# A change to a kernel

A Trainium2 kernel in raw Bass. Each change is traced through the code before it is run; then its result is given, and at the end why.

## The inputs

From the reference program:

~~~python
kernel_name = 'mk_adj_preln_d1_adj_r2_5f6166'
_drawn_inputs = setup_inputs
def setup_inputs(seed: int=0):
    np.random.seed(seed)
    _w = jnp.asarray
    def _rec_inputs():
        import jax
        import jax.numpy as jnp
        _gk = jax.random.key(seed)
        x = 7.22e-05 + 1 * jax.random.normal(jax.random.fold_in(_gk, 1), (64, 128, 1024), jnp.float32)
        _a = jax.random.bernoulli(jax.random.fold_in(_gk, 2), 0.03125, (128, 128))
        _a = jnp.logical_or(_a, jnp.swapaxes(_a, -1, -2))
        _a = jnp.logical_or(_a, jnp.eye(128, dtype=bool))
        _af = _a.astype(jnp.float32)
        _af = _af * jax.random.uniform(jax.random.fold_in(_gk, 3), (128, 128), jnp.float32, 0.05, 0.27663)
        adj = _af
        return (x, adj)
    x, adj = _rec_inputs()
    def _L0_gnn_setup():
        import jax, jax.numpy as jnp
        import numpy as np
        N, B, T = (1024, 16, 128)
        key = jax.random.key(seed)
        k1, k2, k3, k4 = jax.random.split(key, 4)
        x = jax.random.normal(k1, (B, T, N), dtype=jnp.float32)
        weight = jax.random.normal(k2, (T, T), dtype=jnp.float32) * (1.0 / np.sqrt(T))
        bias = jax.random.normal(k3, (T,), dtype=jnp.float32) * 0.01
        u = jax.random.uniform(k4, (N * N, 2), dtype=jnp.float32, minval=1e-06, maxval=1.0 - 1e-06)
        gumbel = -jnp.log(-jnp.log(u))
        return {'x': x, 'weight': weight, 'bias': bias, 'gumbel': gumbel}
    _L0_gnn_all = _L0_gnn_setup()
    _L0_gnn_in = {k: v for k, v in _L0_gnn_all.items() if k in ('bias', 'gumbel')}
    del _L0_gnn_all
    return {'x': x, 'adj': adj, 'L0_gnn_bias': _L0_gnn_in['bias'], 'L0_gnn_gumbel': _L0_gnn_in['gumbel']}
def setup_inputs(seed=0):
    import zlib
    import numpy as np
    out = dict(_drawn_inputs(seed))
    spreads = {}
    factors = {'L0_gnn_bias': 6.683, 'L0_gnn_gumbel': 5.902}
    for name, (base, spread) in spreads.items():
        noise = np.random.default_rng([zlib.crc32(name.encode()), seed]).standard_normal(out[name].shape)
        drawn = base * np.exp(spread * noise) if base else spread * noise
        out[name] = jnp.asarray(drawn.astype(out[name].dtype))
    for name, factor in factors.items():
        out[name] = (out[name] * factor).astype(out[name].dtype)
    return out
~~~

## The kernel

This version passes the check below. Parts that the changes do not touch are left out, as marked.

~~~python
from contextlib import ExitStack
import concourse.bass as bass
from concourse import mybir
ALU = mybir.AluOpType
ACT = mybir.ActivationFunctionType
AX_X = mybir.AxisListType.X
F32 = mybir.dt.float32
F16 = mybir.dt.float16
BF16 = mybir.dt.bfloat16
P = 128
BODY1 = 16
KEPT = (0, 8)
KEEP_AFTER = (4, 15)
POOL_SUMS = (0, 3, 6, 8, 12)
VECTOR_SUMS = (10, 12, 14)
NORM_GROUPS = ((0, 2), (2, 2), (4, 4), (8, 4), (12, 2), (14, 2))
BODY = 8
RESIDENT = 0
GUMBEL_SLOTS = 7
GUMBEL_AFTER = (1, 5, 9, 13)
EPS = 1e-5
NORM_MIN = 1e-12
TINY = 1e-30
COMMON_SCALE = 0.125
W_SCALE = 1024.0
Y_SCALE = 256.0
A_SCALE = 2.0 ** 14
Q_MIN = 1e-6
def gnn_kernel(nc, x, adj, bias, gumbel, out):
    B, T, N = x.shape
    C = N // P
    H = 512
    TRIPS1, TRIPS = B // BODY1, B // BODY
    NG, HS = len(NORM_GROUPS), 8
    PAIRS = BODY // 2
    HC = C // 2
    NP, NT, NK = len(POOL_SUMS), BODY1 - len(POOL_SUMS), len(KEPT)
    TENSOR_SUMS = tuple(j for j in range(BODY1) if j not in POOL_SUMS)
# ... lines 39 to 41 left out
    with ExitStack() as ctx:
        def sb(name, shape, dt=F32):
            return ctx.enter_context(nc.sbuf_tensor(name, shape, dt))
        def sem(name):
            return ctx.enter_context(nc.semaphore(name))
# ... lines 47 to 54 left out
        ident = sb("ident", [P, P])
# ... lines 56 to 69 left out
        minus_one = sb("minus_one", [P, 4])
        neg_half = sb("neg_half", [P, C])
        neg_quarter = sb("neg_quarter", [P, C])
        rstd = sb("rstd", [P, B])
        nbias = sb("nbias", [P, B])
        norm2 = sb("norm2", [P, C])
        rnorm = sb("rnorm", [P, C])
        degree = sb("degree", [P, C])
        degree_min = sb("degree_min", [P, C])
        has_deg = sb("has_deg", [P, C])
        q_raw = sb("q_raw", [P, C])
        qf = sb("qf", [P, C])
        row_count = sb("row_count", [P, C])
        alone = sb("alone", [P, C])
        col2 = sb("col2", [P, 2])
        top = sb("top", [1, 2])
        top_b = sb("top_b", [P, 2])
        k0 = sb("k0", [P, 2])
        w_count = sb("w_count", [P, 2])
        q_top = sb("q_top", [P, 1])
        q_inv = sb("q_inv", [P, 1])
        kappa = sb("kappa", [P, 1])
        w_out = sb("w_out", [P, 1])
        w_abs = obuf[:, 2, 0:P]
        adjm = xring[:, 0:4, :].bitcast(BF16).rearrange("p a (b n) -> p (a b) n", b=2)
        nmask = xring[:, 4:8, :].bitcast(BF16).rearrange("p a (b n) -> p (a b) n", b=2)
        S, sq, xn = (hring[:, k, :] for k in (0, 1, 3))
        x1 = ([xring[:, k, :] for k in range(8)] + [ybuf[:, k, :] for k in range(7)] + [obuf[:, 0, :]])
        gum7 = a16[:, :, :, :, :].bitcast(F32).rearrange("p k m c n -> p (k m c n)").rearrange(
            "p (r n) -> p r n", r=GUMBEL_SLOTS)
        gum = [gum7[:, k, :] for k in range(GUMBEL_SLOTS)] + [
            obuf[:, 2:4, :].rearrange("p a n -> p (a n)")]
        g0, g1 = ([g.rearrange("p (d g) -> p g d", g=2)[:, k, :] for g in gum] for k in (0, 1))
        margin = g0
        h1 = [hring[:, k, :] for k in range(4)] + [zbuf[:, k, :] for k in (1, 2, 3)] + [obuf[:, 1, :]]
        acc = zbuf[:, 0, :]
        def tile16(half, mat, k, dt=F16):
            return a16[:, half, mat, 2 * k:2 * k + 2, :].bitcast(dt).rearrange("p c n -> p (c n)")
        masked = [tile16(e // 4, 5 + e // 2 % 2, e % 2) for e in range(C)]
        adjt = [tile16(e // 4, 1 + e // 2 % 2, e % 2, BF16) for e in range(C)]
        masked_t = [tile16(0, 0, k) for k in (0, 1)]
        square_t = [a16[:, 0, m, :, :].bitcast(F32).rearrange("p c n -> p (c n)") for m in (3, 4)]
        rows_hi, rows_lo = xring[:, 4:8, :], xring[:, 0:4, :]
        spare = hring[:, 3:5, :].rearrange("p a (b n) -> p (a b) n", b=2)
        x_first = {j: obuf[:, j, :] for j in (1, 2, 3)}
        z = zbuf[:, :, :].rearrange("p a (b n) -> p (a b) n", b=2)
        y16 = ybuf[:, :, :].bitcast(F16).rearrange("p a n -> p (a n)").rearrange(
            "p (q k u n) -> p q k u n", q=2, k=2, u=7)
        h32 = hring[:, 2, :]
        h16 = [hring[:, k, :].bitcast(F16).rearrange("p (k n) -> p k n", k=2) for k in (0, 1)]
        o = [[obuf[:, 2 * q + b, :] for b in (0, 1)] for q in (0, 1)]
        ps = ctx.enter_context(nc.psum_tensor("ps", [P, 8, H], F32))
        pair = [ps[:, 2 * k:2 * k + 2, :].rearrange("p a n -> p (a n)") for k in range(4)]
        ps_avg = pair[0]
        ps_xw1 = pair[1]
        ps_w = ps[:, 7, :]
        ps_norm = ps[:, 6, 0:C]
        ps_bc = pair[1]
        ps_sim = [pair[2], pair[0]]
        ps_sym = [pair[1], pair[3], pair[2], pair[0]]
        ps_com = [pair[1], pair[0]]
        ps_adjt = pair[2]
        ps_top = [ps[:, 6, :], ps[:, 0, :]]
        ps_q = pair[2]
        ps_a, ps_b, ps_d = ([ps[:, 3 * q + k, :] for q in (0, 1)] for k in range(3))
        ps_xw2 = pair[3]
        s_consts = sem("consts_loaded")
        s_x1 = [sem(f"x1_loaded{j}") for j in range(BODY1)]
        s_gum = [sem(f"gumbel_loaded{k}") for k in range(C)]
        s_x2 = [sem(f"x2_loaded{j}") for j in range(BODY)]
        s_store = [sem(f"stored{k}") for k in range(4)]
        s_ident = sem("ident_built")
        s_wabs = sem("w_abs_ready")
        s_wsum = sem("w_sums_ready")
        s_w = sem("w_unit_ready")
        s_wchain = sem("w_chain")
        s_bn = sem("bn_stats_done")
        s_bnseen = sem("bn_stats_seen")
        s_mom = sem("moments_ready")
        s_pchain = sem("pool_chain")
        s_norm = sem("norms_ready")
        s_h = sem("h_ready")
        s_hpe = sem("h_summed_by_tensor")
        s_hpool = sem("h_summed_by_pool")
        s_xw1 = sem("xw1_ready")
# ... lines 155 to 168 left out
        s_com = sem("common_ready")
        s_alone = sem("alone_ready")
        s_edge = sem("lonely_loops_dropped")
        s_adjtp = sem("adj_transposed")
        s_adjt = sem("adj_transposed_in_sbuf")
        s_m = sem("masked_count_ready")
        s_mt = sem("masked_count_transposed_ready")
        s_deg = sem("degree_ready")
        s_degmin = sem("degree_bounded")
        s_qraw = sem("q_raw_ready")
        s_q = sem("q_ready")
        s_qrow = sem("q_row_in_psum")
        s_colmax = sem("column_maxima_ready")
        s_topT = sem("maxima_transposed")
        s_top = sem("top_ready")
        s_topb = sem("top_broadcast")
        s_cnt = sem("top_count_read")
        s_k0 = sem("k0_ready")
        s_kap = sem("kappa_chain")
        s_wout = sem("w_out_ready")
        s_e = sem("root_ready")
        s_a32 = sem("a32_ready")
        s_t = sem("t_ready")
        s_t3 = sem("t3_ready")
        s_ahi = sem("a_high_ready")
        s_alo = sem("a_low_ready")
        s_xf = [sem(f"x_first_loaded{j}") for j in (1, 2, 3)]
        s_h32 = sem("h32_ready")
        s_hhi = sem("h_high_ready")
        s_hlo = sem("h_low_ready")
        s_xw2 = sem("xw2_ready")
        s_z = sem("z_ready")
        s_zs = sem("z_sums_ready")
        s_yhi = sem("y_high_ready")
        s_y = sem("y_ready")
        s_mm = sem("product_ready")
        s_v = sem("partial_sum_read")
        s_c = sem("block_read")
        s_out = sem("out_ready")
        block = ctx.enter_context(nc.Block())
        def norm_group(j):
            return [a + n > j for a, n in NORM_GROUPS].index(True)
        CHUNKS = [c + HC * k for c in range(HC) for k in (0, 1)]
        LO, HI = slice(0, H), slice(H, N)
        GROUPS = ((0, 2), (2, 1), (3, 2), (5, 2))
        MADE = (0, 3, 2, 4, 5, 1, 6)
# ... lines 215 to 222 left out
            def load1(i, j):
                sp.wait_ge(s_h, BODY1 * (i - 1) + j + 1)
                sp.dma_start(x1[j], x[BODY1 * i + j]).then_inc(s_x1[j], 16)
            def load_gumbel(c):
                sp.dma_start(gum[c], gumbel_rows[c]).then_inc(s_gum[c], 16)
# ... lines 228 to 246 left out
            def store_and_reload(i, j, more):
                sp.wait_ge(s_out, BODY * i + j + 1)
                sp.dma_start(out[BODY * i + j], o[j // 2 % 2][j % 2]).then_inc(s_store[j % 4], 16)
                if more:
                    sp.dma_start(xring[:, j, :], x[BODY * (i + 1) + j]).then_inc(s_x2[j], 16)
# ... lines 252 to 259 left out
        def _(pool):
            nc.gpsimd.memset(neg_half[:], -0.5).then_inc(s_pchain, 1)
            nc.gpsimd.memset(eps[:], EPS).then_inc(s_pchain, 1)
            nc.gpsimd.memset(minus_one[:], -1.0).then_inc(s_pchain, 1)
            nc.gpsimd.memset(acc, 0.0).then_inc(s_pchain, 1)
            nc.gpsimd.memset(ones[:], 1.0).then_inc(s_pchain, 1)
            nc.gpsimd.memset(neg_quarter[:], -0.25).then_inc(s_pchain, 1)
            pool.wait_ge(s_pchain, 6)
            nc.gpsimd.affine_select(out=ident[:], in_=ones[:], compare_op=ALU.is_equal, fill=0.0, base=0,
                                    pattern=[[-1, P]], channel_multiplier=1).then_inc(s_ident, 1)
            pool.wait_ge(s_ident, 1)
            nc.gpsimd.tensor_copy(ident16[:], ident[:]).then_inc(s_ident, 1)
            def norms(i, g):
                i, g = i + g // NG, g % NG
                a, n = NORM_GROUPS[g]
                done = 6 + 3 * (NG * i + g)
                pool.wait_ge(s_mom, BODY1 * i + a + n)
                nc.gpsimd.tensor_tensor(var_eps[:, 0:n], moments[:, a:a + n, 1], eps[:, 0:n],
                                        ALU.add).then_inc(s_pchain, 1)
                nc.gpsimd.tensor_tensor(neg_mean[:, 0:n], moments[:, a:a + n, 0], minus_one[:, 0:n],
                                        ALU.mult).then_inc(s_pchain, 1)
                pool.wait_ge(s_pchain, done + 2)
                r = rstd[:, bass.ds(BODY1 * i + a, n)]
                nc.gpsimd.tensor_tensor(r, var_eps[:, 0:n], neg_half[:, 0:n], ALU.pow).then_inc(s_pchain, 1)
                pool.wait_ge(s_pchain, done + 3)
                nc.gpsimd.tensor_tensor(nbias[:, bass.ds(BODY1 * i + a, n)], neg_mean[:, 0:n], r,
                                        ALU.mult).then_inc(s_norm, 1)
                pool.wait_ge(s_norm, NG * (i + 1) + g + 1)
            def add(i, j):
                k = POOL_SUMS.index(j)
                pool.wait_ge(s_h, BODY1 * i + j + 1)
                pool.wait_ge(s_hpool, NP * (i + 1) + k)
                nc.gpsimd.tensor_tensor(acc, acc, h1[j % HS], ALU.add).then_inc(s_hpool, 1)
            pool.sem_inc(s_hpool, NP)
            pool.sem_inc(s_norm, NG)
            def sums(i, more, except_for=()):
                for g, (a, n) in enumerate(NORM_GROUPS):
                    if more or g + 1 < NG:
                        norms(i, g + 1)
                    for j in range(a, a + n):
                        if j in POOL_SUMS and j not in except_for:
                            add(i, j)
            norms(0, 0)
            with pool.Fori(0, TRIPS1 - 1) as i:
                sums(i, True)
            sums(TRIPS1 - 1, False, VECTOR_SUMS)
            pool.wait_ge(s_n2s, 1)
            nc.gpsimd.tensor_tensor(rnorm[:], norm2[:], neg_half[:], ALU.pow).then_inc(s_rn, 1)
            def z_sums(r):
                pool.wait_ge(s_z, 2 * r + 2)
                pool.wait_ge(s_y, 4 * r + 4)
                nc.gpsimd.tensor_tensor(z[:, 4, :], z[:, 0, :], z[:, 3, :], ALU.add).then_inc(s_zs, 1)
                pool.wait_ge(s_zs, 4 * r + 1)
                nc.gpsimd.tensor_tensor(z[:, 5, :], z[:, 4, :], z[:, 1, :], ALU.subtract).then_inc(s_zs, 1)
                nc.gpsimd.tensor_tensor(z[:, 6, :], z[:, 1, :], z[:, 0, :], ALU.subtract).then_inc(s_zs, 1)
                pool.wait_ge(s_zs, 4 * r + 2)
                nc.gpsimd.tensor_tensor(z[:, 7, :], z[:, 2, :], z[:, 5, :], ALU.subtract).then_inc(s_zs, 1)
            def roots(n, a, b):
                pool.wait_ge(s_degmin, 2 * n + 2)
                nc.gpsimd.tensor_tensor(q_raw[:, a:b], degree_min[:, a:b], neg_quarter[:, a:b],
                                        ALU.pow).then_inc(s_qraw, 1)
            pool.wait_ge(s_cnt, 1)
            nc.gpsimd.tensor_tensor(k0[:, 1:2], k0[:, 0:1], neg_half[:, 0:1], ALU.pow).then_inc(s_k0, 1)
            z_sums(0)
            roots(0, 0, 6)
            z_sums(1)
            roots(1, 6, C)
            pool.wait_ge(s_a32, C)
            pool.wait_ge(s_t, 1)
            nc.gpsimd.tensor_tensor(rows_hi[:, :, HI], rows_lo[:, :, HI], rows_hi[:, :, HI],
                                    ALU.subtract).then_inc(s_t3, 1)
            with pool.Fori(2, TRIPS * PAIRS) as r:
                z_sums(r)
        @block.scalar
        def _(act):
            def relu1(i, j):
                act.wait_ge(s_norm, NG * (i + 1) + norm_group(j) + 1)
                last = (j + BODY1 - HS) % BODY1
                trip = i + 1 if j >= HS else i
                if last in POOL_SUMS:
                    act.wait_ge(s_hpool, NP * trip + POOL_SUMS.index(last) + 1)
                else:
                    act.wait_ge(s_hpe, NT * trip + TENSOR_SUMS.index(last) + 1)
                t = BODY1 * i + j
                nc.scalar.activation(h1[j % HS], x1[j], ACT.Relu, bias=nbias[:, bass.ds(t, 1)],
                                     scale=rstd[:, bass.ds(t, 1)]).then_inc(s_h, 1)
            def keep(n):
                act.wait_ge(s_xw1, n + 1)
                nc.scalar.activation(xw_res[:, bass.ds(n, 1), :].rearrange("p a n -> p (a n)"),
                                     ps_xw1, ACT.Copy).then_inc(s_xw1used, 1)
            act.wait_ge(s_wchain, 5)
            nc.scalar.activation(w_unit[:], w_inv[:], ACT.Copy).then_inc(s_w, 1)
            act.sem_inc(s_xw1used, 1)
            with act.Fori(0, TRIPS1) as i:
                for j in range(BODY1):
                    relu1(i, j)
                    if j in KEEP_AFTER:
                        keep(NK * i + KEEP_AFTER.index(j))
            for half, m in enumerate((LO, HI)):
                act.wait_ge(s_S, half + 1)
                nc.scalar.activation(sq[:, m], S[:, m], ACT.Square, scale=1.0 / B).then_inc(s_sq, 1)
            for c in range(0, C, 2):
                act.wait_ge(s_sym, c + 1)
                nc.scalar.activation(nmask[:, c, :], ps_sym[c % 4], ACT.Sign,
                                     accum_out=row_count[:, c:c + 1]).then_inc(s_mask[0], 1)
            def relu2(i, q, b):
# ... lines 366 to 380 left out
                bias, scale = nbias[:, bass.ds(t, 1)], rstd[:, bass.ds(t, 1)]
                nc.scalar.activation(h32, src, ACT.Relu, bias=bias, scale=scale).then_inc(s_h32, 1)
                nc.scalar.activation(h16[b][:, 0, :], src, ACT.Relu, bias=bias, scale=scale).then_inc(s_hhi, 1)
            def z_of(i, q, b):
                i, q = i + q // PAIRS, q % PAIRS
                j, r = 2 * q + b, PAIRS * i + q
                if b == 0:
                    act.wait_ge(s_y, 4 * r + 4)
                if j == RESIDENT:
                    src = xw_res[:, bass.ds(i, 1), :].rearrange("p a (m n) -> p (a m) n", m=2)
                else:
                    act.wait_ge(s_xw2, (BODY - 1) * i + j + 2)
                    src = ps_xw2.rearrange("p (m n) -> p m n", m=2)
                dst = z[:, 1:3, :] if b == 0 else z[:, 0:4:3, :]
                nc.scalar.activation(dst, src, ACT.Copy, scale=Y_SCALE / W_SCALE).then_inc(s_z, 1)
            def y_high(i, q, g):
                i, q = i + q // PAIRS, q % PAIRS
                r = PAIRS * i + q
                if g == 0:
                    act.wait_ge(s_z, 2 * r + 1)
                    act.wait_ge(s_mm, 7 * (r + 1))
                elif g == 1:
                    act.wait_ge(s_z, 2 * r + 2)
                else:
                    act.wait_ge(s_zs, 4 * r + 2 * g - 2)
                a, n = GROUPS[g]
                nc.scalar.activation(y16[:, q % 2, 0, a:a + n, :], z[:, a + 1:a + 1 + n, :],
                                     ACT.Copy).then_inc(s_yhi, 1)
            def partial(i, q, k):
                r = PAIRS * i + q
                if k == 0:
                    act.wait_ge(s_store[2 * (q % 2)], 16 * ((PAIRS // 2) * i + q // 2 + 1))
                    act.wait_ge(s_store[2 * (q % 2) + 1], 16 * ((PAIRS // 2) * i + q // 2 + 1))
                if k == 1:
                    act.wait_ge(s_c, 4 * r + 6)
                act.wait_ge(s_mm, 14 + 7 * r + (1, 2, 3)[k])
                dst = (o[q % 2][0][:, 0:H], p5[:], o[q % 2][0][:, H:N])[k]
                src = (ps_b, ps_d, ps_b)[k][q % 2]
                nc.scalar.activation(dst, src, ACT.Identity, bias=bias_sb[:, 0:1],
                                     scale=w_out[:, 0:1]).then_inc(s_v, 1)
            def act_pair(i, q, ahead1, ahead2):
                partial(i, q, 0)
# ... lines 423 to 437 left out
            def turned(e):
                act.wait_ge(s_adjtp, e + 1)
                nc.scalar.activation(adjt[e], ps_adjt, ACT.Copy).then_inc(s_adjt, 1)
            def degree_of(e):
                act.wait_ge(s_mt, e + 1)
                if e >= 2:
                    act.wait_ge(s_deg, e - 1)
                nc.scalar.activation(square_t[e % 2], masked_t[e % 2], ACT.Square,
                                     accum_out=degree[:, e:e + 1]).then_inc(s_deg, 1)
            relu2(0, 0, 1)
            z_of(0, 0, 0)
# ... lines 449 to 456 left out
            degree_of(1)
            relu2(0, 1, 1)
            turned(3)
            degree_of(2)
            y_high(0, 0, 2)
            turned(4)
            degree_of(3)
            y_high(0, 0, 3)
            turned(5)
            degree_of(4)
            z_of(0, 1, 0)
            y_high(0, 1, 0)
            turned(6)
            degree_of(5)
            z_of(0, 1, 1)
            y_high(0, 1, 1)
            turned(7)
            degree_of(6)
            degree_of(7)
            y_high(0, 1, 2)
            y_high(0, 1, 3)
            def square(rows, k, c):
                if k == 0 and c == 0:
                    act.wait_ge(s_kap, 3)
                act.wait_ge(s_e, HC * k + c + 1)
                nc.scalar.activation(rows[:, c, :], rows[:, c, :], ACT.Square,
                                     scale=kappa[:, 0:1]).then_inc(s_a32, 1)
            def high(mat, src):
                nc.scalar.activation(a16[:, 0, mat, :, :], src, ACT.Copy).then_inc(s_ahi, 1)
            for c in range(HC):
                square(rows_hi, 0, c)
            act.wait_ge(s_a32, HC)
            high(0, rows_hi[:, :, LO])
            square(rows_lo, 1, 0)
            square(rows_lo, 1, 1)
            act.wait_ge(s_t, 1)
            high(3, spare)
            square(rows_lo, 1, 2)
            square(rows_lo, 1, 3)
            act.wait_ge(s_a32, C)
            high(2, rows_lo[:, :, HI])
            act.wait_ge(s_t, 2)
            high(4, rows_hi[:, :, LO])
            act.wait_ge(s_t3, 1)
            high(5, rows_hi[:, :, HI])
            high(1, rows_lo[:, :, LO])
            act.wait_ge(s_wout, 1)
            partial(0, 0, 0)
# ... lines 505 to 518 left out
        def _(pe):
# ... lines 520 to 527 left out
            for m in range(2):
                nc.tensor.matmul(ps_avg[:, m * H:m * H + P], zeros[:], ones[:], start=True, stop=True,
                                 skip_group_check=True)
            def stay_awake(dst, n, start=True):
                for _ in range(n):
                    nc.tensor.matmul(dst, zeros[:], ones[:], start=start, stop=True, skip_group_check=True)
            def bcast(dst, col, half):
                for c in range(half * HC, (half + 1) * HC):
                    mm = nc.tensor.matmul(dst[:, c * P:(c + 1) * P], col[:, c:c + 1].broadcast_to([P, P]), ident[:],
                                          start=True, stop=True, skip_group_check=True)
                return mm
            pe.wait_ge(s_w, 1)
            def sums(i, except_for=()):
                for j in range(BODY1):
                    h = h1[j % HS]
                    if j in KEPT:
                        pe.wait_ge(s_h, BODY1 * i + j + 1)
                        pe.wait_ge(s_xw1used, NK * i + KEPT.index(j) + 1)
                        for c in range(C):
                            mm = nc.tensor.matmul(ps_xw1[:, c * P:(c + 1) * P], h[:, c * P:(c + 1) * P], w_unit[:],
                                                  start=True, stop=True, skip_group_check=True)
                        mm.then_inc(s_xw1, 1)
                    if j in TENSOR_SUMS and j not in except_for:
                        pe.wait_ge(s_h, BODY1 * i + j + 1)
                        for m in (LO, HI):
                            mm = nc.tensor.matmul(ps_avg[:, m], ident[:], h[:, m], start=False, stop=True,
                                                  skip_group_check=True)
                        mm.then_inc(s_hpe, 1)
            with pe.Fori(0, TRIPS1 - 1) as i:
                sums(i)
            sums(TRIPS1 - 1, VECTOR_SUMS)
            stay_awake(ps[:, 6, 2 * P:3 * P], 12)
            for c in range(C):
                pe.wait_ge(s_sq, c // HC + 1)
                mm = nc.tensor.matmul(ps_norm[:, c:c + 1], sq[:, c * P:(c + 1) * P], ones[:, 0:1],
                                      start=True, stop=True, skip_group_check=True)
            mm.then_inc(s_n2, 1)
            stay_awake(ps[:, 7, 2 * P:3 * P], 7)
            pe.wait_ge(s_rn, 1)
            for half in (0, 1):
                bcast(ps_bc, rnorm, half).then_inc(s_bc, 1)
            for c in range(C):
                if c >= 2:
                    pe.wait_ge(s_adj, c - 1)
                for m in range(2):
                    if c == 0:
                        pe.wait_ge(s_xn, m + 1)
                    mm = nc.tensor.matmul(ps_sim[c % 2][:, m * H:(m + 1) * H], xn[:, c * P:(c + 1) * P],
                                          xn[:, m * H:(m + 1) * H], start=True, stop=True)
                mm.then_inc(s_sim, 1)
            def sym_start(c):
                for m in (LO, HI):
                    nc.tensor.matmul(ps_sym[c % 4][:, m], ident16[:], adjm[:, c, m], start=True, stop=False,
                                     skip_group_check=True)
                nc.tensor.matmul(ps_sym[c % 4][:, c * P:(c + 1) * P], ident16[:], ident16[:],
                                 start=False, stop=False, skip_group_check=True)
            def sym_part(c, k):
                return nc.tensor.matmul(ps_sym[c % 4][:, k * P:(k + 1) * P], adjm[:, k, c * P:(c + 1) * P], ident16[:],
                                        start=False, stop=True, skip_group_check=True)
            for k in range(C):
# ... lines 588 to 593 left out
                if k >= 1:
                    for c in (0, 1):
                        mm = sym_part(c, k)
                        if k == C - 1:
                            mm.then_inc(s_sym, 1)
            for c in range(2, C):
                if c >= 4:
                    pe.wait_ge(s_mask[c % 2], c // 2 - 1)
                sym_start(c)
                for k in range(C):
                    mm = sym_part(c, k)
                mm.then_inc(s_sym, 1)
            def turn(n):
                pe.wait_ge(s_colmax, n + 1)
                nc.tensor.transpose(ps_top[n][0:1, 0:P], col2[:, n:n + 1], ident[:]).then_inc(s_topT, 1)
            def spread(n):
                pe.wait_ge(s_top, n + 1)
                nc.tensor.matmul(ps_top[n][:, P:P + 1], ones[0:1, :], top[:, n:n + 1], start=True, stop=True,
                                 skip_group_check=True).then_inc(s_topb, 1)
            def turn_adj(e):
                if e == 0:
                    pe.wait_ge(s_edge, C)
                pe.wait_ge(s_adjt, e)
                c = CHUNKS[e]
                for k in range(C):
                    mm = nc.tensor.matmul(ps_adjt[:, k * P:(k + 1) * P], adjm[:, k, c * P:(c + 1) * P], ident16[:],
                                          start=True, stop=True, skip_group_check=True)
                mm.then_inc(s_adjtp, 1)
            def xw_of(i, q, b):
                i, q = i + q // PAIRS, q % PAIRS
# ... lines 624 to 631 left out
                for c in range(C):
                    for hk, wk in ((0, 0), (0, 1), (1, 0)):
                        mm = nc.tensor.matmul(ps_xw2[:, c * P:(c + 1) * P], h16[b][:, hk, c * P:(c + 1) * P],
                                              w16[:, wk, :], start=(hk == wk == 0), stop=(hk == 1),
                                              skip_group_check=True)
                mm.then_inc(s_xw2, 1)
            pe.wait_ge(s_mask[0], 3)
            pe.wait_ge(s_mask[1], 3)
            for e, c in enumerate(CHUNKS):
# ... lines 641 to 643 left out
                for k in range(C):
                    if e == 0:
                        for n in {c % 2, k % 2}:
                            pe.wait_ge(s_mask[n], max(c, k) // 2 + 1)
                    if e >= 1 and k == HC:
                        turn_adj(e)
                    for m in range(2):
                        mm = nc.tensor.matmul(ps_com[e % 2][:, m * H:(m + 1) * H], nmask[:, k, c * P:(c + 1) * P],
                                              nmask[:, k, m * H:(m + 1) * H], start=(k == 0), stop=(k == C - 1),
                                              skip_group_check=True)
                mm.then_inc(s_com, 1)
                if e == 0:
                    turn(0)
                    turn_adj(0)
                if e == 1:
                    spread(0)
                    xw_of(0, 0, 1)
                if e == 3:
                    xw_of(0, 1, 0)
                if e == 6:
                    xw_of(0, 1, 1)
            pe.wait_ge(s_m, C)
            turn(1)
            pe.wait_ge(s_adjt, C)
            for half in (0, 1):
                for c in range(half * HC, (half + 1) * HC):
                    e = CHUNKS.index(c)
                    mm = nc.tensor.matmul(ps_q[:, c * P:(c + 1) * P], qf[:, e:e + 1].broadcast_to([P, P]), ident[:],
                                          start=True, stop=True, skip_group_check=True)
                mm.then_inc(s_qrow, 1)
            spread(1)
            def product(q, u, mat, bank, start):
                for c in range(HC):
                    for yk, ak in ((0, 0), (0, 1), (1, 0)):
                        mm = nc.tensor.matmul(bank[q % 2], y16[:, q % 2, yk, u, c * P:(c + 1) * P],
                                              a16[:, ak, mat, c, :], start=(start and c == yk == ak == 0),
                                              stop=(c == HC - 1 and yk == 1), skip_group_check=True)
                mm.then_inc(s_mm, 1)
            def pe_pair(i, q, ahead1, first=False):
                r = PAIRS * i + q
                def made(mat):
                    if first:
                        pe.wait_ge(s_alo, MADE.index(mat) + 1)
                pe.wait_ge(s_y, 4 * r + 5)
                pe.wait_ge(s_c, 4 * r + 4)
                made(0)
                product(q, 0, 0, ps_b, True)
                if ahead1:
                    xw_of(i, q + 1, 0)
                pe.wait_ge(s_y, 4 * r + 7)
                made(3)
                product(q, 3, 3, ps_d, True)
                pe.wait_ge(s_v, 3 * r + 1)
                made(4)
                product(q, 4, 4, ps_b, False)
                if ahead1:
                    xw_of(i, q + 1, 1)
                pe.wait_ge(s_y, 4 * r + 8)
                pe.wait_ge(s_v, 3 * r + 2)
                product(q, 6, 2, ps_d, False)
                pe.wait_ge(s_v, 3 * r + 3)
                made(5)
                product(q, 5, 5, ps_b, False)
                made(1)
                product(q, 1, 1, ps_a, True)
                pe.wait_ge(s_c, 4 * r + 10)
                made(6)
                product(q, 2, 6, ps_b, False)
            pe_pair(0, 0, False, True)
            pe.wait_ge(s_e, C)
            for q in range(1, PAIRS):
                pe_pair(0, q, True)
            with pe.Fori(1, TRIPS - 1) as i:
                for q in range(PAIRS):
                    pe_pair(i, q, True)
            for q in range(PAIRS):
                pe_pair(TRIPS - 1, q, q + 1 < PAIRS)
        @block.vector
        def _(dve):
            dve.sem_inc(s_c, 8)
            dve.sem_inc(s_y, 4)
            dve.sem_inc(s_hlo, 1)
            nc.vector.memset(zeros[:], 0.0).then_inc(s_wchain, 1)
            dve.wait_ge(s_consts, 32)
            nc.vector.scalar_tensor_tensor(out=w_abs, in0=w[:], scalar=-1.0, in1=w[:], op0=ALU.mult,
                                           op1=ALU.max).then_inc(s_wabs, 1)
            dve.wait_ge(s_wsum, 1)
            nc.vector.tensor_scalar(w_inv[:], ps_w[:, 0:P], TINY, None, ALU.max).then_inc(s_wchain, 1)
            nc.vector.tensor_scalar(w_sum[:], ps_w[:, P:P + 1], TINY, None, ALU.max).then_inc(s_wchain, 1)
            dve.wait_ge(s_wchain, 3)
            nc.vector.reciprocal(w_unit[:], w_inv[:]).then_inc(s_wchain, 1)
            dve.wait_ge(s_wchain, 4)
            nc.vector.scalar_tensor_tensor(out=w_inv[:], in0=w_unit[:], scalar=W_SCALE, in1=w[:], op0=ALU.mult,
                                           op1=ALU.mult).then_inc(s_wchain, 1)
            dve.wait_ge(s_wchain, 5)
            nc.vector.tensor_copy(w16[:, 0, :], w_inv[:]).then_inc(s_wchain, 1)
# ... lines 740 to 753 left out
            def margin_of(c):
                dve.wait_ge(s_gum[c], 16)
                nc.vector.tensor_tensor(margin[c], g1[c], g0[c], ALU.subtract).then_inc(s_margin, 1)
# ... lines 757 to 776 left out
            dve.wait_ge(s_n2, 1)
            nc.vector.tensor_scalar(norm2[:], ps_norm, NORM_MIN ** 2, None, ALU.max).then_inc(s_n2s, 1)
            margin_of(4)
            for half, m in enumerate((LO, HI)):
                dve.wait_ge(s_bc, half + 1)
                dve.wait_ge(s_S, half + 1)
                nc.vector.scalar_tensor_tensor(out=xn[:, m], in0=S[:, m], scalar=1.0 / B, in1=ps_bc[:, m],
                                               op0=ALU.mult, op1=ALU.mult).then_inc(s_xn, 1)
            for c in range(C):
                if c >= 1 and c + 4 < C:
# ... lines 787 to 794 left out
            for k in (0, 1):
                dve.wait_ge(s_mask[k], C // 2)
            nc.vector.tensor_scalar(alone[:], row_count[:], 1.5, None, ALU.is_lt).then_inc(s_alone, 1)
            nc.vector.tensor_reduce(col2[:, 0:1], row_count[:], AX_X, ALU.max).then_inc(s_colmax, 1)
            dve.wait_ge(s_alone, 1)
            def top_of(n):
                dve.wait_ge(s_topT, n + 1)
                nc.vector.tensor_reduce(top[:, n:n + 1], ps_top[n][0:1, 0:P], AX_X, ALU.max).then_inc(s_top, 1)
            def h_low(i, q, b):
                i, q = i + q // PAIRS, q % PAIRS
                j = 2 * q + b
                if j == RESIDENT:
                    return
                n = (BODY - 1) * i + j - 1
                dve.wait_ge(s_h32, n + 1)
                dve.wait_ge(s_hhi, n + 1)
                nc.vector.tensor_tensor(h16[b][:, 1, :], h32, h16[b][:, 0, :], ALU.subtract).then_inc(s_hlo, 1)
            for c in range(C):
                d = adjm[:, c, c * P:(c + 1) * P]
                nc.vector.scalar_tensor_tensor(out=d, in0=ident16[:], scalar=alone[:, c:c + 1], in1=d,
                                               op0=ALU.mult, op1=ALU.is_lt).then_inc(s_edge, 1)
            def y_low(i, q, g):
                i, q = i + q // PAIRS, q % PAIRS
                dve.wait_ge(s_yhi, 4 * (PAIRS * i + q) + g + 1)
                a, n = GROUPS[g]
                nc.vector.tensor_tensor(y16[:, q % 2, 1, a:a + n, :], z[:, a + 1:a + 1 + n, :],
                                        y16[:, q % 2, 0, a:a + n, :], ALU.subtract).then_inc(s_y, 1)
            def mask(e):
                dve.wait_ge(s_com, e + 1)
                nc.vector.scalar_tensor_tensor(out=masked[e], in0=ps_com[e % 2], scalar=COMMON_SCALE,
                                               in1=adjm[:, CHUNKS[e], :], op0=ALU.mult, op1=ALU.mult).then_inc(s_m, 1)
            def mask_t(e):
                dve.wait_ge(s_com, e + 1)
                dve.wait_ge(s_adjt, e + 1)
                if e >= 2:
                    dve.wait_ge(s_deg, e - 1)
                nc.vector.scalar_tensor_tensor(out=masked_t[e % 2], in0=ps_com[e % 2], scalar=COMMON_SCALE,
                                               in1=adjt[e], op0=ALU.mult, op1=ALU.mult).then_inc(s_mt, 1)
            def bound(n, a, b):
                dve.wait_ge(s_deg, b)
                nc.vector.tensor_scalar(degree_min[:, a:b], degree[:, a:b], TINY, None, ALU.max).then_inc(s_degmin, 1)
                nc.vector.tensor_scalar(has_deg[:, a:b], degree[:, a:b], 0.0, None, ALU.is_gt).then_inc(s_degmin, 1)
            def root(n, a, b):
                dve.wait_ge(s_degmin, 2 * n + 2)
                dve.wait_ge(s_qraw, n + 1)
                nc.vector.tensor_tensor(qf[:, a:b], q_raw[:, a:b], has_deg[:, a:b], ALU.mult).then_inc(s_q, 1)
            dve.wait_ge(s_edge, C)
            top_of(0)
            mask(0)
            h_low(0, 0, 1)
            dve.wait_ge(s_topb, 1)
            nc.vector.tensor_scalar(k0[:, 0:1], ps_top[0][:, P:P + 1], COMMON_SCALE, None, ALU.mult).then_inc(s_cnt, 1)
            mask_t(0)
            dve.wait_ge(s_cnt, 1)
            nc.vector.tensor_scalar(w_count[:, 0:1], w_sum[:, 0:1], k0[:, 0:1], 1.0 / (A_SCALE * Y_SCALE), ALU.mult,
                                    ALU.mult).then_inc(s_cnt, 1)
            mask(1)
            y_low(0, 0, 0)
# ... lines 853 to 867 left out
            mask_t(6)
            y_low(0, 1, 0)
            bound(0, 0, 6)
            mask_t(7)
            mask(7)
            root(0, 0, 6)
            y_low(0, 1, 1)
            bound(1, 6, C)
            root(1, 6, C)
            dve.wait_ge(s_q, 2)
            nc.vector.tensor_reduce(col2[:, 1:2], qf[:], AX_X, ALU.max).then_inc(s_colmax, 1)
            def rooted(rows, k, c):
                e = 2 * c + k
                nc.vector.scalar_tensor_tensor(out=rows[:, c, :], in0=masked[e], scalar=qf[:, e:e + 1], in1=ps_q,
                                               op0=ALU.mult, op1=ALU.mult).then_inc(s_e, 1)
            def low(mat, src):
                dve.wait_ge(s_ahi, MADE.index(mat) + 1)
                nc.vector.tensor_tensor(a16[:, 1, mat, :, :], src, a16[:, 0, mat, :, :],
                                        ALU.subtract).then_inc(s_alo, 1)
            top_of(1)
            y_low(0, 1, 2)
            dve.wait_ge(s_qrow, 2)
            rooted(rows_hi, 0, 0)
            dve.wait_ge(s_topb, 2)
            nc.vector.tensor_scalar(q_top[:], ps_top[1][:, P:P + 1], Q_MIN, None, ALU.max).then_inc(s_kap, 1)
            rooted(rows_hi, 0, 1)
            dve.wait_ge(s_kap, 1)
            nc.vector.reciprocal(q_inv[:], q_top[:]).then_inc(s_kap, 1)
            rooted(rows_hi, 0, 2)
            dve.wait_ge(s_kap, 2)
            dve.wait_ge(s_k0, 1)
            nc.vector.tensor_scalar(kappa[:], q_inv[:], k0[:, 1:2], A_SCALE ** 0.5, ALU.mult,
                                    ALU.mult).then_inc(s_kap, 1)
            dve.wait_ge(s_cnt, 2)
            nc.vector.tensor_scalar(w_out[:], q_top[:], q_top[:, 0:1], w_count[:, 0:1], ALU.mult,
                                    ALU.mult).then_inc(s_wout, 1)
            rooted(rows_hi, 0, 3)
            rooted(rows_lo, 1, 0)
            rooted(rows_lo, 1, 1)
            dve.wait_ge(s_a32, HC)
            nc.vector.tensor_tensor(spare, rows_hi[:, :, HI], rows_hi[:, :, LO], ALU.subtract).then_inc(s_t, 1)
            rooted(rows_lo, 1, 2)
            rooted(rows_lo, 1, 3)
            low(0, rows_hi[:, :, LO])
            low(3, spare)
            dve.wait_ge(s_a32, C)
            dve.wait_ge(s_t, 1)
            dve.wait_ge(s_alo, 1)
            nc.vector.tensor_tensor(rows_hi[:, :, LO], rows_lo[:, :, HI], spare, ALU.subtract).then_inc(s_t, 1)
            low(2, rows_lo[:, :, HI])
            low(4, rows_hi[:, :, LO])
            dve.wait_ge(s_t, 2)
            dve.wait_ge(s_alo, 2)
            nc.vector.tensor_tensor(spare, rows_lo[:, :, LO], rows_hi[:, :, LO], ALU.subtract).then_inc(s_t, 1)
            low(5, rows_hi[:, :, HI])
            low(1, rows_lo[:, :, LO])
            def upper0(i, q):
                r, ob = PAIRS * i + q, o[q % 2][0]
                dve.wait_ge(s_mm, 14 + 7 * r + 4)
                dve.wait_ge(s_v, 3 * r + 3)
                nc.vector.scalar_tensor_tensor(out=ob[:, HI], in0=ps_d[q % 2], scalar=w_out[:, 0:1], in1=ob[:, HI],
                                               op0=ALU.mult, op1=ALU.add).then_inc(s_c, 1)
            def upper1(i, q):
                r, ob = PAIRS * i + q, o[q % 2][1]
                dve.wait_ge(s_mm, 14 + 7 * r + 5)
                dve.wait_ge(s_v, 3 * r + 2)
                nc.vector.scalar_tensor_tensor(out=ob[:, HI], in0=ps_b[q % 2], scalar=w_out[:, 0:1], in1=p5[:],
                                               op0=ALU.mult, op1=ALU.add).then_inc(s_c, 1)
            def add_x(i, q, b):
                j, ob = 2 * q + b, o[q % 2][b]
                dve.wait_ge(s_c, 8 + 4 * (PAIRS * i + q) + 3 + b)
                dve.wait_ge(s_x2[j], 16 * (i + 1))
                nc.vector.tensor_tensor(ob, ob, xring[:, j, :], ALU.add).then_inc(s_out, 1)
            def lower0(i, q):
                r, ob = PAIRS * i + q, o[q % 2][0]
                dve.wait_ge(s_mm, 14 + 7 * r + 6)
                nc.vector.scalar_tensor_tensor(out=ob[:, LO], in0=ps_a[q % 2], scalar=w_out[:, 0:1], in1=ob[:, LO],
                                               op0=ALU.mult, op1=ALU.add).then_inc(s_c, 1)
            def lower1(i, q):
                r, ob = PAIRS * i + q, o[q % 2][1]
                dve.wait_ge(s_mm, 14 + 7 * r + 7)
                nc.vector.tensor_scalar(ob[:, LO], ps_b[q % 2], w_out[:, 0:1], bias_sb[:, 0:1], ALU.mult,
                                        ALU.add).then_inc(s_c, 1)
# ... lines 951 to 986 left out
_INS = ["x", "adj", "L0_gnn_bias", "L0_gnn_gumbel"]
_OUTS = [((64, 128, 1024), "float32")]
def kernel(**inputs):
# ... lines 990 to 995 left out
    for name in _INS:
        a = _np.ascontiguousarray(inputs[name])
        arrays[f"in_{name}_dram"] = a
        args.append(nc.dram_tensor(f"in_{name}_dram", a.shape, _mybir.dt.from_np(a.dtype), kind="ExternalInput").ap())
    for i, (shape, dtype) in enumerate(_OUTS):
        dt = _mybir.dt.from_np(_np.dtype(dtype))
        args.append(nc.dram_tensor(f"out_{i}_dram", shape, dt, kind="ExternalOutput").ap())
# ... lines 1003 to 1007 left out
~~~

## The check

Each version is built for the chip and then run in the instruction-level simulator with its race detector on. The run must end, and the outputs must be finite and agree with the reference within bounds. A version can fail by a data race, a semaphore race, a deadlock, NaN or inf, wrong values, a read of memory that it has not written, or a refusal by the build. The simulator fills memory that was never written with NaN and refuses most reads of bytes that still belong to an earlier tile.

## Change 1, to the kernel above

~~~diff
--- before.py
+++ after.py
@@ -88,8 +88,9 @@
         w_count = sb("w_count", [P, 2])
         q_top = sb("q_top", [P, 1])
         q_inv = sb("q_inv", [P, 1])
-        kappa = sb("kappa", [P, 1])
+        kappa = sb("kappa", [P, C])
         w_out = sb("w_out", [P, 1])
+        kappa_lo = kappa[:, HC:C]
         w_abs = obuf[:, 2, 0:P]
         adjm = xring[:, 0:4, :].bitcast(BF16).rearrange("p a (b n) -> p (a b) n", b=2)
         nmask = xring[:, 4:8, :].bitcast(BF16).rearrange("p a (b n) -> p (a b) n", b=2)
@@ -109,6 +110,7 @@
         adjt = [tile16(e // 4, 1 + e // 2 % 2, e % 2, BF16) for e in range(C)]
         masked_t = [tile16(0, 0, k) for k in (0, 1)]
         square_t = [a16[:, 0, m, :, :].bitcast(F32).rearrange("p c n -> p (c n)") for m in (3, 4)]
+        q_row = square_t[1]
         rows_hi, rows_lo = xring[:, 4:8, :], xring[:, 0:4, :]
         spare = hring[:, 3:5, :].rearrange("p a (b n) -> p (a b) n", b=2)
         x_first = {j: obuf[:, j, :] for j in (1, 2, 3)}
@@ -187,6 +189,8 @@
         s_kap = sem("kappa_chain")
         s_wout = sem("w_out_ready")
         s_e = sem("root_ready")
+        s_elo = sem("lower_root_ready")
+        s_qsb = sem("q_row_in_sbuf")
         s_a32 = sem("a32_ready")
         s_t = sem("t_ready")
         s_t3 = sem("t3_ready")
@@ -324,6 +328,9 @@
             roots(0, 0, 6)
             z_sums(1)
             roots(1, 6, C)
+            pool.wait_ge(s_qsb, 1)
+            for c in range(HC):
+                nc.gpsimd.tensor_tensor(rows_lo[:, c, :], masked[2 * c + 1], q_row, ALU.mult).then_inc(s_elo, 1)
             pool.wait_ge(s_a32, C)
             pool.wait_ge(s_t, 1)
             nc.gpsimd.tensor_tensor(rows_hi[:, :, HI], rows_lo[:, :, HI], rows_hi[:, :, HI],
@@ -475,12 +482,15 @@
             degree_of(7)
             y_high(0, 1, 2)
             y_high(0, 1, 3)
+            act.wait_ge(s_qrow, 2)
+            act.wait_ge(s_deg, C)
+            nc.scalar.activation(q_row, ps_q, ACT.Copy).then_inc(s_qsb, 1)
             def square(rows, k, c):
                 if k == 0 and c == 0:
-                    act.wait_ge(s_kap, 3)
-                act.wait_ge(s_e, HC * k + c + 1)
+                    act.wait_ge(s_kap, 4)
+                act.wait_ge((s_e, s_elo)[k], c + 1)
                 nc.scalar.activation(rows[:, c, :], rows[:, c, :], ACT.Square,
-                                     scale=kappa[:, 0:1]).then_inc(s_a32, 1)
+                                     scale=(kappa_lo[:, c:c + 1] if k else kappa[:, 0:1])).then_inc(s_a32, 1)
             def high(mat, src):
                 nc.scalar.activation(a16[:, 0, mat, :, :], src, ACT.Copy).then_inc(s_ahi, 1)
             for c in range(HC):
@@ -710,7 +720,8 @@
                 made(6)
                 product(q, 2, 6, ps_b, False)
             pe_pair(0, 0, False, True)
-            pe.wait_ge(s_e, C)
+            pe.wait_ge(s_e, HC)
+            pe.wait_ge(s_qsb, 1)
             for q in range(1, PAIRS):
                 pe_pair(0, q, True)
             with pe.Fori(1, TRIPS - 1) as i:
@@ -896,18 +907,17 @@
             rooted(rows_hi, 0, 2)
             dve.wait_ge(s_kap, 2)
             dve.wait_ge(s_k0, 1)
-            nc.vector.tensor_scalar(kappa[:], q_inv[:], k0[:, 1:2], A_SCALE ** 0.5, ALU.mult,
+            nc.vector.tensor_scalar(kappa[:, 0:1], q_inv[:], k0[:, 1:2], A_SCALE ** 0.5, ALU.mult,
                                     ALU.mult).then_inc(s_kap, 1)
             dve.wait_ge(s_cnt, 2)
             nc.vector.tensor_scalar(w_out[:], q_top[:], q_top[:, 0:1], w_count[:, 0:1], ALU.mult,
                                     ALU.mult).then_inc(s_wout, 1)
             rooted(rows_hi, 0, 3)
-            rooted(rows_lo, 1, 0)
-            rooted(rows_lo, 1, 1)
+            dve.wait_ge(s_kap, 3)
+            nc.vector.tensor_scalar(kappa_lo, qf[:].rearrange("p (c k) -> p k c", k=2)[:, 1, :], kappa[:, 0:1], None,
+                                    ALU.mult).then_inc(s_kap, 1)
             dve.wait_ge(s_a32, HC)
             nc.vector.tensor_tensor(spare, rows_hi[:, :, HI], rows_hi[:, :, LO], ALU.subtract).then_inc(s_t, 1)
-            rooted(rows_lo, 1, 2)
-            rooted(rows_lo, 1, 3)
             low(0, rows_hi[:, :, LO])
             low(3, spare)
             dve.wait_ge(s_a32, C)
~~~

### Trace

1. The hunks in order.
 - `kappa` grows from [P,1] to [P,C], and `kappa_lo` is columns 4:8.
 - `q_row` names `square_t[1]`, which is `a16` half 0, mat 4, as F32.
 - Semaphores `s_elo` and `s_qsb` are new.
 - Pool gains four multiplies into `rows_lo`, after `roots(1, 6, C)`.
 - ACT gains a copy `ps_q` to `q_row`. Its `square` waits on `s_kap` 4 and `s_elo`, with a new scale for the lower rows.
 - PE waits on `s_e` HC and `s_qsb` 1 instead of `s_e` C.
 - DVE loses four `rooted(rows_lo, ...)` and gains the `kappa_lo` product.

2. Arithmetic. Before, lower row c held masked[2c+1]·qf[2c+1]·q_row, squared with scale kappa. Now Pool writes masked[2c+1]·q_row and the scale is kappa·qf[2c+1]. `qf[:].rearrange("p (c k) -> p k c", k=2)[:, 1, :]` picks columns 1, 3, 5, 7, so `kappa_lo[:, c]` uses qf[2c+1]. For c=0 that is column 1, for c=3 column 7. Values agree up to rounding.

3. Shapes and legality. `kappa_lo` is [P,4], its input [P,4] and its scalar `kappa[:, 0:1]` is [P,1] F32. ACT's scale is a [P,1] slice. Pool's operands (`masked` F16, `q_row` F32, `rows_lo` F32) are all in SBUF and 1024 elements long, so Pool touches no PSUM. `kappa` grows by 28 bytes per partition.

4. `s_kap` count. `q_top` makes 1, `q_inv` 2, `kappa` 3 and `kappa_lo` 4. DVE has `dve.wait_ge(s_kap, 3)` before reading `kappa[:, 0:1]`, which covers the same-engine read after write. ACT starts its squares at 4, so both kappa parts have landed. Only DVE increments, in sequence.

5. Could ACT's wait for 4 close a cycle? On DVE `kappa_lo` follows `rooted(rows_hi, 0, 3)` and precedes `dve.wait_ge(s_a32, HC)`. Nothing in front of it needs a square. DVE then waits for the four upper squares, whose needs are `s_e` 1 to 4 and `s_kap` 4, all already issued. No cycle there.

6. Pool's path. `pool.wait_ge(s_qsb, 1)` needs ACT's copy, which follows `y_high(0, 1, 3)`. That one waits for `s_zs` 4·1+2·3−2 = 8, which is given by `z_sums(1)`, earlier on Pool. The copy also needs `s_qrow` 2, hence `s_colmax` 2, hence `s_q` 2, hence `s_qraw` 2, from `roots(1, 6, C)`, just before the new wait. The chain runs forward.

7. May Pool write `rows_lo`, which lies over `adjm` in xring slots 0:4? PE's readers of `adjm` are `turn_adj` and the symmetry matmuls. PE waits `s_adjt` C before forming `ps_q`, and `s_adjt` follows `s_adjtp`. DVE's readers are `mask(e)`, and PE waits `s_m` C before `turn(1)`. Both orders reach Pool through `s_qrow`, then `s_qsb`. The writes of `masked` come the same way. Closed by those waits.

8. `q_row` over `square_t[1]`. The last writer, `degree_of(7)`, is ordered by `act.wait_ge(s_deg, C)`. The next writer is `high(4, ...)`, behind `s_a32` C. The lower squares in that count each waited on `s_elo`, the last on 4, so Pool has read `q_row` four times. `masked` occupies mats 5 and 6 and `masked_t` mat 0, so nothing printed between those points touches mat 4.

9. `masked` odd tiles against the later a16 writes: e=1 is half 0 mat 5, e=3 half 0 mat 6, e=5 half 1 mat 5, e=7 half 1 mat 6. `high(5)` comes after `s_a32` C and `low(5)` after `s_ahi` 5, so Pool's reads are finished. The printed mat 6 source is the third `spare` result, behind `s_t` 2 and so behind `s_a32` C. The mat 6 calls themselves are left out.

10. Removed `s_e` increments. The total is now 4. The printed waits on it are ACT's `c + 1`, at most 4, and PE's HC = 4. Waits in the left-out DMA and engine lines cannot be checked.

11. `ps_q` reuse by PE. `ps_q` is `pair[2]`, banks 4 and 5. Pair q=1 writes `ps_a` bank 3, `ps_b` bank 4 and `ps_d` bank 5. Readers of `ps_q` are now DVE's four upper `rooted` (`s_e` 4) and ACT's copy (`s_qsb` 1). Both are waited for ahead of the loop over q. The first pair uses banks 0, 1 and 2 only. Closed.

12. Are the two readers of `ps_q` ordered against each other? ACT runs `act.wait_ge(s_qrow, 2)`, `act.wait_ge(s_deg, C)`, then `nc.scalar.activation(q_row, ps_q, ACT.Copy)`. DVE runs `dve.wait_ge(s_qrow, 2)`, then `rooted(rows_hi, 0, 0)` with `in1=ps_q`. `s_deg` was complete earlier, since `bound(1, 6, C)` feeds qf and so `s_qrow`. Both engines are therefore released by the same increment.

13. ACT may arrive late through its `y_high(0, 1, 3)` wait, and DVE late through `top_of(1)` and `y_low(0, 1, 2)`, but neither forces an order. DVE reads `ps_q` four times with full 1024-column operands. `rooted(rows_hi, 0, 1)` to `(0, 3)` wait only on DVE's own chain, `s_k0` and `s_cnt`; none waits on `s_qsb`. ACT's copy waits on no `s_e`. So the copy over banks 4 and 5, all quadrants, may coincide with DVE's reads of those banks.

14. Does read against read matter? The Trainium skill's PSUM page says two engines on one bank and quadrant at once raise `PSUM_COLLISION`, ScalarE reading with VectorE reading included, and that colliding reads mostly return wrong data. Before the change only DVE read `ps_q`, so this pairing is new. In the printed code the other banks shared by ACT and DVE are ordered: `upper0` waits on `s_v` before reading `ps_d`, for example. Whether the race detector reports a pair of reads is the open point.

15. Remaining places. Pool's subtraction into `rows_hi[:, :, HI]` still waits `s_a32` C and `s_t` 1. DVE's first `spare` comes two products earlier but keeps its `s_a32` HC. `low(0)` and `low(3)` wait on `s_ahi`. No fault there.

16. Weighing. Values, counts and lifetimes close on the printed lines. The one place that does not close is the unordered ACT and DVE reading of `ps_q`, banks 4 and 5, a PSUM bank conflict by the cited rule. The forecast is a conflict reported there, with real doubt because both accesses are reads.

Verdict before the run: it fails with a data race (chance of passing: 45 in 100).

### Result

The version failed with a data race.

~~~text
PsumBankConflict: PSUM bank conflict (core 0): Activation READ(ps) and the earlier DVE READ(ps) both use PSUM bank 4, partitions 0-31, and nothing orders them: the earlier instruction is DVE instruction #276 and engine Activation is only synchronized with DVE instructions through #273.
Prior Instruction I-4455 : DVE TensorScalarPtr wait:S[q_row_in_psum]>=2 out=[dt.float32@xring_set+4096:[[8192, 128], [1, 1024]]] in=[dt.float16@a16_set+10240:[[28672, 128], [1, 1024]], dt.float32@qf_set:[[8, 128], [1, 1]], dt.float32@ps_set+2048:[[4096, 128], [1, 1024]]] op0=AluOpType.mult reverse0=False op1=AluOpType.mult reverse1=False apply_transpose=False is_tensor_scalar_addr=False is_scalar_tensor_tensor=True is_tensor_tensor_scan=False negate_second_output=False  update:S[root_ready]++1
Current Instruction I-1154 : ACT Activation wait:S[degree_ready]>=8 out=[dt.float32@a16_set+4096:[[14336, 128], [1, 1024]]] in=[dt.float32@ps_set+2048:[[4096, 128], [1, 1024]], 0, 1, 0] func=ActivationFunctionType.Copy  update:S[q_row_in_sbuf]++1
~~~

## Trying a fix

Steps 12 to 14 found this fault. The message pairs ACT's copy I-1154 with DVE's I-4455, instruction #276, both reading bank 4; ACT is synchronized only through #273. A repair can order copy and reads; making DVE wait for `s_qsb` lets the copy go first, keeping Pool's input early.

~~~diff
--- before.py
+++ after.py
@@ -899,4 +899,5 @@
             y_low(0, 1, 2)
             dve.wait_ge(s_qrow, 2)
+            dve.wait_ge(s_qsb, 1)
             rooted(rows_hi, 0, 0)
             dve.wait_ge(s_topb, 2)
~~~

All four `rooted` reads of `ps_q` now follow ACT's completed copy. The copy needs `s_deg`, `s_qrow` and ACT's earlier `y_high` calls; their inputs come from DVE and Pool work ahead of the new wait, so no cycle appears. No count or space total changes. The remaining risk is a fault that this stop hid, chiefly in left-out DMA lines that may rely on `s_e` or on the old order of writes to `rows_lo`. Chance of passing: 85 in 100.

The patched version passed the check.

The run confirms that with DVE waiting on `s_qsb` the conflict is gone and none that it hid shows; the patched version was not run on a chip. The patch cures the fault and keeps the whole change. It gives up the overlap of DVE's four upper products with ACT's copy, and they now also wait for `y_high(0, 1, 3)` ahead of that copy. The other place would be ACT, waiting for `s_e` at `HC` before the copy; that was not run.

## Why change 1 failed

The rule, in the message and on the Trainium skill's PSUM page, is that two engines on one bank and quadrant at the same time collide, reads included. Before the change these lines were safe because DVE alone read the q row.

A chip would be harmed wherever the reads overlap: the page measured ScalarE-read with VectorE-read raising the error and mostly returning wrong data. This kernel on a chip is not run.

The trace in hindsight. The forecast was right. Steps 12 to 14 decided it.

Step 13 is false where it says the later products "wait only on DVE's own chain, `s_k0` and `s_cnt`". `dve.wait_ge(s_topb, 2)`, met by PE's `spread(1)`, also stands before `rooted(rows_hi, 0, 1)`. It orders nothing against the ACT copy, so the finding holds.

Step 14's statement that the other shared banks are ordered was shown by one example only. Its doubt whether a pair of reads is reported is settled: it is. Step 7 names only `mask(e)` as DVE's reader of `adjm`, which is incomplete: the `s_edge` loop reads and writes its diagonal blocks too. `dve.wait_ge(s_edge, C)` puts that loop before `mask(0)`, so the order step 7 found holds. Step 9 miscounts in "the third `spare` result": the printed lines write `spare` twice, and the result behind `s_t` 2 is the second, the third increment of `s_t`. Steps 9 and 10 said openly that they met left-out lines.

To carry over. When a change gives a PSUM bank an access from a second engine in the same quadrant, look for a wait that orders the two accesses, even if both are reads and whichever columns they touch. A common semaphore from the producer does not order two readers against each other.
